# A change to a kernel

A Trainium2 kernel in raw Bass. Each change is traced through the code before it is run; then its result is given, and at the end why.

## The inputs

From the reference program:

~~~python
kernel_name = 'mk_flamingo_gated_d1_seqx_r4_ba1ed9'
~~~

The reference program's inputs, by name, type and shape:

~~~text
x: float32 [4, 512, 512]
fside_BxS2xS2_0: float32 [4, 512, 512]
ctx_1024: float32 [4, 512, 256]
g_xattn: float32 [1]
g_ffn: float32 [1]
L0_ffn_gate_w: float32 [16, 512]
L0_ffn_gate_b: float32 [16]
L0_ffn_w1_shared: float32 [512, 352]
L0_ffn_w2_shared: float32 [352, 512]
L0_ffn_w3_shared: float32 [512, 352]
L0_ffn_w1_routed: float32 [16, 512, 352]
L0_ffn_w2_routed: float32 [16, 352, 512]
L0_ffn_w3_routed: float32 [16, 512, 352]
~~~

## The kernel

This version passes the check below. Parts that the changes do not touch are left out, as marked.

~~~python
from contextlib import ExitStack
import concourse.bass as bass
from concourse import mybir
F32 = mybir.dt.float32
F32R = mybir.dt.float32r
BF16 = mybir.dt.bfloat16
I32 = mybir.dt.int32
U32 = mybir.dt.uint32
SIZE = {F32: 4, F32R: 4, BF16: 2, I32: 4, U32: 4}
ALU = mybir.AluOpType
ACT = mybir.ActivationFunctionType
AX = mybir.AxisListType
P = 128
TOPK = 4
QMAX = 127.0
Q_EPS = 1e-6
LN_EPS = 1e-5
ROUND = 1.5 * 2.0**23
ROWS = 4
def flamingo_moe(nc, x, w_gate_up, w_down, g_xattn, g_ffn, gate_w, gate_b, w1_shared, w2_shared,
                 w3_shared, w1_routed, w2_routed, w3_routed, out):
    B, S, D = x.shape
    I = w_down.shape[2]
    NE, _, H = w1_routed.shape
    TOK = B * S
    KC = D // P
    TT = TOK // P
    HSTEP = (H - P) // 2
    HC = [(0, HSTEP), (HSTEP, HSTEP), (2 * HSTEP, P)]
    assert S == ROWS * P and D == 4 * P and I == 2 * P and 2 * P < H < 3 * P and H % 2 == 0 and NE == 16
    TILES = (TOK * TOPK + NE * (P - 1)) // P
    CLEARS = 3 * (B - 1)
    CLEAR = (TILES + CLEARS - 1) // CLEARS
    REGION = P + TOK
    W13 = KC * 2 * H
    W2 = len(HC) * D
    ROW = D + NE
    LINEARS = {1: KC, 2: I // P}
    SCATTERS = ROWS * TOPK
    BE = ROWS * TOPK * NE
    x_rows = x.rearrange("b (r p) d -> b p r d", p=P)
    out_rows = out.rearrange("b (r p) d -> (b r) p d", p=P)
    dispatched = nc.dram_tensor("dispatched", [NE * REGION, ROW], F32, kind="Internal").ap()
    expert_out = nc.dram_tensor("expert_out", [CLEARS * CLEAR * P, D], F32, kind="Internal").ap()
    with ExitStack() as ctx:
        place = [(nc.sbuf_base + 31) // 32 * 32]
        def sb(name, shape, dt, at=None):
            n = SIZE[dt]
            for s in shape[1:]:
                n *= s
            where = place[0] if at is None else at
            if at is None:
                place[0] += (n + 31) // 32 * 32
            assert where + n <= nc.sbuf_usable_end, (name, where, n)
            return nc.alloc_sbuf_tensor_at(name, shape, dt, offset=where)
        def sem(name):
            return ctx.enter_context(nc.semaphore(name))
        bank = [ctx.enter_context(nc.psum_tensor(f"bank{i}", [P, 512], F32)) for i in range(8)]
# ... lines 59 to 83 left out
        onehot_all = sb("onehot_all", [P, TT * TOPK * NE], F32)
        row_all = sb("row_all", [P, TT * TOPK], F32)
# ... lines 86 to 158 left out
        shifted = sb("shifted", [P, TT * TOPK, NE], F32, at=shifted_at)
# ... lines 160 to 164 left out
        row_base = sb("row_base", [P, NE], F32)
        out_row_f = sb("out_row_f", [P, TT * TOPK], F32)
        out_row = sb("out_row", [P, TT * TOPK], U32)
# ... lines 168 to 205 left out
        def xn2_of(b):
            return xn2_last if b == B - 1 else xn2
        def acc_tile(t):
            return acc[:, bass.ds(t * D, D)]
        def ring13(half, slot_at, c, m):
            return half[:, bass.ds(slot_at + (c * 2 + m) * H, H)]
        def ring2(half, slot_at, c):
            return half[0:HC[c][1], bass.ds(slot_at + c * D, D)]
        STEPS = B + 3
        def parts(i):
            return i < B, 1 <= i <= B, 2 <= i <= B + 1, i >= 3
        block = ctx.enter_context(nc.Block())
        @block.sync
        def _(sp):
# ... lines 220 to 223 left out
            def load_batch(b):
                xb = x_rows[bass.ds(b, 1)].rearrange("a p r d -> (a p) r d")
                sp.dma_start(acc[:, bass.ds(b * ROWS * D, ROWS * D)].rearrange(
                    "p (r d) -> p r d", r=ROWS), xb).then_inc(s["x_loaded"], 16)
            def load_weights(b):
                src = w_gate_up[bass.ds(b, 1)].rearrange("a (r p) d -> p (a r) d", p=P)
                sp.dma_start(wa1[:, :, :], src).then_inc(s["wa1_loaded"], 16)
            def load_down(b):
                src = w_down[bass.ds(b, 1)].rearrange("a (r p) d -> p (a r) d", p=P)
                sp.dma_start(wa2[:, :, :], src).then_inc(s["wa2_loaded"], 16)
# ... lines 234 to 244 left out
            sp.dma_start(dispatched.rearrange("(e q) d -> q e d", e=NE)[0:P, :, :],
                         zero_rows[:, :].unsqueeze(1).to_broadcast([P, NE, ROW])).then_inc(
                             s["pads_written"], 16)
            sp.wait_ge(s["tables_ready"], 1)
# ... lines 249 to 251 left out
            def load_tile(t, k):
                row = sp.value_load(tab_row[0:1, bass.ds(t, 1)], min_val=0,
                                    max_val=NE * REGION - P)
                sp.dma_start(x_in[k][:, :], dispatched[bass.ds(row, P), :]).then_inc(tile_in[k], 16)
            def store_tile(t, k):
                sp.dma_start(expert_out[bass.ds(t * P, P), :], y_out[k][:, :]).then_inc(
                    y_stored[k], 16)
# ... lines 259 to 278 left out
            for k in range(2):
                sp.wait_ge(y_stored[k], 16 * ((TILES + 1 - k) // 2))
            sp.wait_ge(s["out_stored"], 16 * TT)
        @block.gpsimd
        def _(pool):
            g = nc.gpsimd
            own = [0]
            def done(ins):
                own[0] += 1
                ins.then_inc(s["pool_chain"], 1)
            def fence():
                pool.wait_ge(s["pool_chain"], own[0])
            def wait_alone():
                pool.nop(nofuse=True)
# ... lines 293 to 321 left out
            def load_hidden(m, w):
                pool.dma_start(raw13[:, :, m, :], w.rearrange("(c p) h -> p c h", p=P)).then_inc(
                    s[("raw1_in", "raw3_in")[m]], 16)
            def load_out(w2):
                pool.dma_start(raw2[0:HSTEP, 0:2, :], w2[0:2 * HSTEP, :].rearrange(
                    "(c p) n -> p c n", c=2)).then_inc(s["raw2_in"], 16)
                pool.dma_start(raw2[:, 2, :], w2[2 * HSTEP:H, :]).then_inc(s["raw2_in"], 16)
            def load_routed(e):
                def part(which):
                    w = {1: w1_routed, 3: w3_routed, 2: w2_routed}[which]
                    w = w[bass.ds(e, 1)].rearrange("a d h -> (a d) h")
                    load_out(w) if which == 2 else load_hidden(which // 2, w)
                return part
            def split_hidden(n, slot, m):
                hi, lo = (ring[:, slot * W13:(slot + 1) * W13].rearrange(
                    "p (c m h) -> p c m h", c=KC, m=2)[:, :, m, :] for ring in (ring13_hi, ring13_lo))
                pool.wait_ge(s[("hi1_in", "hi3_in")[m]], 16 * n + 16)
                g.tensor_tensor(lo, raw13[:, :, m, :], hi.bitcast(F32),
                                ALU.subtract).then_inc(s[("ready1", "ready3")[m]], 1)
            def fill(n, slot, free13, free2, load_next):
                raw_2 = raw2[:, :, :].rearrange("p c n -> p (c n)")
# ... lines 343 to 364 left out
                g.tensor_tensor(ring2_lo[:, at2:at2 + W2], raw_2,
                                ring2_hi[:, at2:at2 + W2].bitcast(F32),
                                ALU.subtract).then_inc(s["ready2"], 1)
                pool.wait_ge(s["ready2"], n + 1)
                wait_alone()
                load_next(2)
            def free():
                pass
# ... lines 373 to 375 left out
            def smoothed_weights(b, L):
                k = wide[L]
                pool.wait_ge(s[f"s_copied{L}"], b + 1)
                g.tensor_tensor(wa[L][:, :, :], wa[L][:, :, :],
                                s_row[L][:, :].unsqueeze(1).to_broadcast([P, ROWS, k]),
                                ALU.mult).then_inc(s[f"ws_ready{L}"], 1)
            def hidden_rows(b):
                pool.wait_ge(s["wsc_e1"], b + 1)
                pool.wait_ge(s["mm_e1"], ROWS * b + ROWS)
                for at, ready in ((0, "gate_half"), (I, "up_half")):
                    g.tensor_tensor(hid[:, :, at:at + I], hid[:, :, at:at + I],
                                    wscale1[:, at:at + I].unsqueeze(1).to_broadcast([P, ROWS, I]),
                                    ALU.mult).then_inc(s[ready], 1)
                pool.wait_ge(s["up_half"], b + 1)
                pool.wait_ge(s["silu_gate"], b + 1)
                g.tensor_tensor(xa2[:, :, :], hid[:, :, 0:I], hid[:, :, I:2 * I],
                                ALU.mult).then_inc(s["a_ready"], 1)
            def residual(b):
                for r in range(ROWS):
                    pool.wait_ge(s["mm_e2"], ROWS * b + r + 1)
                    t = b * ROWS + r
                    g.tensor_tensor(acc_tile(t), out2[r], acc_tile(t),
                                    ALU.add).then_inc(s["x1_done"], 1)
            def scatter(b, these):
                pool.wait_ge(s["rows_ready"], b + 1)
                for j in these:
                    g.indirect_dma_start(
                        out=dispatched, out_offset=bass.IndirectOffsetOnAxis(
                            ap=row_u[:, j:j + 1], axis=0),
                        in_=xn2_of(b)[:, j // TOPK, :], in_offset=None).then_inc(s["scattered"], 16)
# ... lines 406 to 424 left out
            pool.wait_ge(tile_in[0], 16)
            fill(2, 0, lambda: pool.wait_ge(s["sh_h"], TT), lambda: pool.wait_ge(s["sh_y"], TT),
                 load_routed(2))
            pool.wait_ge(s["tables_ready"], 1)
            def refill(n, slot, load_next):
                first = pool.value_load(tab_start[0:1, bass.ds(n - 2, 1)], min_val=0,
                                        max_val=TILES)
                fill(n, slot, lambda: pool.wait_ge(s["d_h"], first),
                     lambda: pool.wait_ge(s["d_y"], first), load_next)
# ... lines 434 to 437 left out
            def add_rows(k):
# ... lines 439 to 444 left out
                if k:
                    pool.wait_ge(s["gathered"], 16 * TT * k)
                for t in range(TT):
                    j = t * TOPK + k
                    g.indirect_dma_start(
                        out=acc_tile(t), out_offset=None, in_=expert_out,
                        in_offset=bass.IndirectOffsetOnAxis(ap=out_row[:, j:j + 1], axis=0),
                        compute_op=ALU.add).then_inc(
                            s["gathered"] if k < TOPK - 1 else last_gathered[t], 16)
                    if k == TOPK - 1 and t >= BEHIND:
                        store_out(t - BEHIND)
            BEHIND = 3
            def store_out(t):
                pool.wait_ge(last_gathered[t], 16)
                pool.dma_start(out_rows[t], acc_tile(t)).then_inc(s["out_stored"], 16)
            pool.wait_ge(s["out_rows_known"], 1)
            add_rows(0)
            refill(NE, 0, lambda which: None)
# ... lines 463 to 467 left out
        def _(pe):
# ... lines 469 to 475 left out
            def hidden(x_hi, x_lo, slot_at, into1, into3, chunks=range(KC)):
                outs = (into1[:, 0:H], into3[:, 0:H])
                for c in chunks:
                    for half, w, stop in ((x_hi, ring13_hi, False), (x_hi, ring13_lo, False),
                                          (x_lo, ring13_hi, True)):
                        for m in range(2):
                            last = mm(outs[m], half[:, c * P:(c + 1) * P],
                                      ring13(w, slot_at, c, m),
                                      start=(c == 0 and half is x_hi and w is ring13_hi),
                                      stop=(c == KC - 1 and stop))
                return last
            def hidden_t(act, into):
                for c, (at, size) in enumerate(HC):
                    last = transpose(into[0:size, c * P:(c + 1) * P], act[:, at:at + size],
                                     ident[:, :])
                return last
            def project(h_hi, h_lo, slot_at, into):
                n = 0
                for c, (_, size) in enumerate(HC):
                    for half, w in ((h_hi, ring2_hi), (h_hi, ring2_lo), (h_lo, ring2_hi)):
                        last = mm(into[:, :], half[0:size, c * P:(c + 1) * P],
                                  ring2(w, slot_at, c), start=(n == 0), stop=(n == 8))
                        n += 1
                return last
            def rows_t(tile, into, c, w):
                for r in range(ROWS):
                    last = transpose(into[:, r * P:(r + 1) * P], tile[:, r, c * P:(c + 1) * P],
                                     ident[:, :])
                return last
            def spread(into, column, chunks):
                for c in range(chunks):
                    last = transpose(into[:, c * P:(c + 1) * P],
                                     column[:, c:c + 1].to_broadcast([P, P]), ident[:, :])
                return last
            def c1(t, r):
                if r:
                    pe.wait_ge(s["sh_prod"], t)
                pe.wait_ge(s["xn2_lo"], t + 1)
                hidden(xt_hi[:, r, :], xt_lo[:, r, :], 0, bank[4], bank[5]).then_inc(s["sh_h"], 1)
            def c2(t, r):
                pe.wait_ge(s["sh_prod"], t + 1)
                if r:
                    pe.wait_ge(s["sh_lo"], t)
                hidden_t(h3[r % 2], bank[6]).then_inc(s["sh_t"], 1)
            def c3(t, r):
                pe.wait_ge(s["sh_lo"], t + 1)
                if r:
                    pe.wait_ge(s["sh_y_e"], t)
                project(ht_hi[r % 2], ht_lo[r % 2], 0, bank[7]).then_inc(s["sh_y"], 1)
            def w_columns(b, L):
                pe.wait_ge(s[f"wa{L}_loaded"], 16 * b + 16)
                if L == 1:
                    if b == 0:
                        pe.wait_ge(s["gate_lo_ready"], 1)
                    else:
                        pe.wait_ge(s["mm_e1"], ROWS * b)
                elif b:
                    pe.wait_ge(s["mm_e2"], ROWS * b)
                for c in range(LINEARS[L]):
# ... lines 535 to 537 left out
            def x_columns(b, L):
                if L == 1:
                    pe.wait_ge(s["xn_ready"], ROWS * b + ROWS)
                else:
                    pe.wait_ge(s["a_ready"], b + 1)
                chunks = LINEARS[L]
                for c in range(chunks):
                    if c < 2:
                        pe.wait_ge(s[f"w_max{L}"], chunks * (b + 1) - 1 + c)
                    else:
                        pe.wait_ge(s[f"x_max{L}"], chunks * b + c - 1)
                    rows_t(xa[L], bank[2 * (L - 1) + c % 2], c, 0).then_inc(s[f"x_t{L}"], 1)
            def smoothing(b, L):
                pe.wait_ge(s[f"smooth{L}"], b + 1)
                for j in (1, 0):
                    spread(bank[2 * (L - 1) + j], small[L]["smooth"][:, j, :],
                           LINEARS[L]).then_inc(s[f"bc{L}"], 1)
            def quantised_t(b, L):
                pairs = LINEARS[L] // 2
                n = 0
                for q, ready, t_done in ((wq[L], f"wq_ready{L}", f"wq_t{L}"),
                                         (xq[L], f"xq_ready{L}", f"xq_t{L}")):
                    pe.wait_ge(s[ready], b + 1)
                    for j in range(pairs):
                        into = bank[2 * (L - 1) + n % 2][:, :].bitcast(BF16)
                        if n >= 2:
                            pe.wait_ge(s[f"wq_e{L}"], 2 * b + j + 1)
                        for i in range(2):
                            for r in range(ROWS):
                                at = (2 * j + i) * P
                                last = transpose(into[:, (i * ROWS + r) * P:(i * ROWS + r + 1) * P],
                                                 q[:, r, at:at + P], ident_b[:, :])
                        last.then_inc(s[t_done], 1)
                        n += 1
            def quantised_mm(b, L):
                pairs = LINEARS[L] // 2
                even, odd = bank[2 * (L - 1)], bank[2 * (L - 1) + 1]
                pe.wait_ge(s[f"xq_e{L}" if pairs == 2 else f"wq_e{L}"], pairs * b + 1)
                spread(even, small[L]["q_scale"][:, 1, :], ROWS).then_inc(s[f"wsc{L}"], 1)
                for r in range(ROWS):
                    if r == 0:
                        pe.wait_ge(s[f"xq_e{L}"], pairs * b + pairs)
                        pe.wait_ge(s[f"wq_e{L}"], pairs * b + pairs)
                    elif r == 1:
                        pe.wait_ge(s[f"wsc_e{L}"], b + 1)
                    else:
                        pe.wait_ge(s[f"mm_e{L}"], ROWS * b + r - 1)
                    for c in range(LINEARS[L]):
                        last = mm((even if r % 2 else odd)[:, :], xq_t[L][:, c, r * P:(r + 1) * P],
                                  wq_t[L][:, c, :], start=(c == 0), stop=(c == LINEARS[L] - 1))
                    last.then_inc(s[f"mm{L}"], 1)
            def normed_t(b):
                if b:
                    pe.wait_ge(s["sh_prod"], ROWS * b)
                for r in range(ROWS):
                    pe.wait_ge(s["xn2_ready"], ROWS * b + r + 1)
                    if r >= 2:
                        pe.wait_ge(s["xn2_lo"], ROWS * b + r - 1)
                    for c in range(KC):
                        last = transpose(bank[4 + r % 2][:, c * P:(c + 1) * P],
                                         xn2_of(b)[:, r, c * P:(c + 1) * P], ident[:, :])
                    last.then_inc(s["xn2_t"], 1)
            def router(b):
                pe.wait_ge(s["xn2_lo"], ROWS * b + ROWS)
                n = 0
                for c in range(KC):
                    for xh, gh in ((xt_hi, gate_hi), (xt_lo, gate_hi), (xt_hi, gate_lo)):
                        last = mm(bank[4][0:NE, :], gh[:, c, :], xh[:, :, c * P:(c + 1) * P],
                                  start=(n == 0), stop=(n == 3 * KC - 1))
                        n += 1
                last.then_inc(s["logits_by_expert"], 1)
            def logits_by_token(b):
                pe.wait_ge(s["logits_copied"], b + 1)
                for r in range(ROWS):
                    last = transpose(beside[:, r * NE:(r + 1) * NE],
                                     logits_t[:, r * P:(r + 1) * P], ident[0:NE, 0:NE])
                last.then_inc(s["logits"], 1)
            def tokens_before(b):
                pe.wait_ge(s["taken_ready"], b + 1)
                for r in range(ROWS + 1):
                    into = beside[:, r * NE:(r + 1) * NE]
                    for q in range(min(r + 1, ROWS)):
                        last = mm(into, (before_b if q == r else ones_b)[:, :],
                                  taken[:, q * NE:(q + 1) * NE], start=(q == 0),
                                  stop=(q == min(r, ROWS - 1)))
                last.then_inc(s["prefix"], 1)
            for i in range(STEPS):
                first, second, shared, late = parts(i)
                b = i - 2
                t = b * ROWS
                if second:
                    w_columns(i - 1, 2)
                if first:
                    w_columns(i, 1)
                if late:
                    c3(t - 3, 1)
                    c1(t - 2, 2)
                if second:
                    x_columns(i - 1, 2)
                if late:
                    c1(t - 1, 3)
                if first:
                    x_columns(i, 1)
                if i == B + 1:
                    normed_t(b)
                if late:
                    c2(t - 2, 2)
                    c2(t - 1, 3)
                if shared and i <= B:
                    normed_t(b)
                if late:
                    c3(t - 2, 2)
                if shared:
                    router(b)
                if second:
                    smoothing(i - 1, 2)
                if first:
                    smoothing(i, 1)
                if late:
                    c3(t - 1, 3)
                if shared:
                    logits_by_token(b)
                    if b == 0:
                        pe.wait_ge(s["ready2"], 1)
                    c1(t, 0)
                if second:
                    quantised_t(i - 1, 2)
                if shared:
                    tokens_before(b)
                    c1(t + 1, 1)
                if second:
                    quantised_mm(i - 1, 2)
                if first:
                    quantised_t(i, 1)
                if shared:
                    pe.wait_ge(s["rows_ready"], b + 1)
                    c2(t, 0)
                    c2(t + 1, 1)
                if first:
                    quantised_mm(i, 1)
                if shared:
                    c3(t, 0)
            pe.wait_ge(s["tables_ready"], 1)
            hbank = [(bank[4], bank[5]), (bank[0], bank[1])]
            def load_t(t, k):
                pe.wait_ge(tile_in[k], 16 * (t // 2 + 1) if isinstance(t, int) else t * 8 + 16 - 8 * k)
                for c in range(KC):
                    last = transpose(bank[2 + k][:, c * P:(c + 1) * P],
                                     x_in[k][:, c * P:(c + 1) * P], ident[:, :])
                last.then_inc(s["xr_t"], 1)
            def tile_step(t, k):
                fixed = isinstance(t, int)
                slot_at = None
                if not fixed or t < TILES:
                    need = pe.value_load(tab_need[0:1, bass.ds(t, 1)], min_val=0,
                                         max_val=NE + 1)
                    slot_at = pe.value_load(tab_slot[0:1, bass.ds(t, 1)], min_val=0,
                                            max_val=1) * W13
                    pe.wait_ge(s["ready3"], need)
                    pe.wait_ge(s["xr_lo_s"], t + 1)
                    if not fixed or t >= 2:
                        pe.wait_ge(s["d_prod"], t - 1)
                    hidden(xr_hi[k], xr_lo[k], slot_at, *hbank[k], chunks=range(KC // 2))
                if not fixed or t >= 1:
                    pe.wait_ge(s["d_act"], t)
                    if not fixed or t >= 2:
                        pe.wait_ge(s["d_lo"], t - 1)
                    hidden_t(h3[1 - k], bank[6]).then_inc(s["d_t"], 1)
                if not fixed or t < TILES:
                    hidden(xr_hi[k], xr_lo[k], slot_at, *hbank[k],
                           chunks=range(KC // 2, KC)).then_inc(s["d_h"], 1)
                if not fixed or t + 1 < TILES:
                    load_t(t + 1, 1 - k)
                if not fixed or t >= 1:
                    slot = pe.value_load(tab_slot[0:1, bass.ds(t - 1, 1)], min_val=0, max_val=1)
                    need = pe.value_load(tab_need[0:1, bass.ds(t - 1, 1)], min_val=0,
                                         max_val=NE + 1)
                    pe.wait_ge(s["ready2"], need)
                    pe.wait_ge(s["d_lo"], t)
                    if not fixed or t >= 2:
                        pe.wait_ge(s["d_y_e"], t - 1)
                    project(ht_hi[1 - k], ht_lo[1 - k], slot * W2, bank[7]).then_inc(s["d_y"], 1)
# ... lines 720 to 728 left out
        def _(act):
            def copy(out, in_):
                return nc.scalar.activation(out, in_, ACT.Copy)
# ... lines 732 to 737 left out
            def norm(b, n):
                act.wait_ge(s[f"ln_var{n}"], b + 1)
                nc.scalar.activation(small[n]["std"][:, :], small[n]["mean_var"][:, :, 1],
                                     ACT.Sqrt, bias=eps_ln[:, :]).then_inc(s[f"ln_std{n}"], 1)
            def smooth_root(b, L):
                act.wait_ge(s[f"ratio{L}"], b + 1)
                nc.scalar.activation(small[L]["ratio"][:, :], small[L]["ratio"][:, :],
                                     ACT.Sqrt).then_inc(s[f"s_raw{L}"], 1)
            def copy_s(b, L):
                act.wait_ge(s[f"bc{L}"], 2 * b + 2)
                copy(s_row[L][:, :], bank[2 * (L - 1)][:, 0:wide[L]]).then_inc(
                    s[f"s_copied{L}"], 1)
            def over_scales(b, L):
                act.wait_ge(s[f"scales{L}"], b + 1)
                for w, t, ready in ((1, wa[L], f"wt{L}"), (0, xa[L], f"xs{L}")):
                    for r in range(ROWS):
                        last = nc.scalar.activation(t[:, r, :], t[:, r, :], ACT.Copy,
                                                    scale=small[L]["q_inv"][:, w, r:r + 1])
                    last.then_inc(s[ready], 1)
            def quantised_copies(b, L):
                pairs = LINEARS[L] // 2
                n = 0
                for dst, t_done, t_read in ((wq_t[L], f"wq_t{L}", f"wq_e{L}"),
                                            (xq_t[L], f"xq_t{L}", f"xq_e{L}")):
                    for j in range(pairs):
                        act.wait_ge(s[t_done], pairs * b + j + 1)
                        copy(dst[:, 2 * j:2 * j + 2, :].rearrange("p c t -> p (c t)"),
                             bank[2 * (L - 1) + n % 2][:, :].bitcast(BF16)).then_inc(s[t_read], 1)
                        n += 1
            def weight_scales(b, L):
                act.wait_ge(s[f"wsc{L}"], b + 1)
                if L == 1:
                    copy(wscale1[:, :], bank[0][:, :]).then_inc(s["wsc_e1"], 1)
                else:
                    nc.scalar.activation(wscale2[:, :], bank[2][:, :], ACT.Copy,
                                         scale=gates[:, 0:1]).then_inc(s["wsc_e2"], 1)
            def first_out(b):
                for r in range(ROWS):
                    act.wait_ge(s["mm1"], ROWS * b + r + 1)
                    nc.scalar.activation(hid[:, r, :], bank[1 - r % 2][:, :], ACT.Copy,
                                         scale=small[1]["q_scale"][:, 0, r:r + 1]).then_inc(
                                             s["mm_e1"], 1)
            def silu_gate(b):
                act.wait_ge(s["gate_half"], b + 1)
                nc.scalar.activation(hid[:, :, 0:I], hid[:, :, 0:I], ACT.Silu).then_inc(
                    s["silu_gate"], 1)
            def normed_halves(b):
                for r in range(ROWS):
                    act.wait_ge(s["xn2_t"], ROWS * b + r + 1)
                    copy(xt_hi[:, r, :], bank[4 + r % 2][:, :]).then_inc(s["xn2_hi"], 1)
            def copy_logits(b):
                act.wait_ge(s["logits_by_expert"], b + 1)
                copy(logits_t[:, :], bank[4][0:NE, :]).then_inc(s["logits_copied"], 1)
            def scores(b):
                act.wait_ge(s["logits"], b + 1)
                nc.scalar.activation(score[:, :], beside[:, 0:ROWS * NE], ACT.Exp,
                                     scale=-1.0).then_inc(s["exp_ready"], 1)
            def a1(t, r):
                act.wait_ge(s["sh_h"], t + 1)
                nc.scalar.activation(h1[r % 2][:, :], bank[4][:, 0:H], ACT.Silu).then_inc(
                    s["sh_h1"], 1)
            def a2(t, r):
                act.wait_ge(s["sh_t"], t + 1)
                copy(ht_hi[r % 2][:, :], bank[6][:, 0:len(HC) * P]).then_inc(s["sh_hi"], 1)
            expert_rows = expert_out.rearrange("(n t p) d -> n p t d", t=CLEAR, p=P)
            def clear_results(n):
                act.dma_start(expert_rows[bass.ds(n, 1)].rearrange("n p t d -> p (n t) d"),
                              zero_rows[:, 0:D].unsqueeze(1).to_broadcast([P, CLEAR, D])).then_inc(
                                  s["cleared"], 16)
            norm(0, 1)
# ... lines 808 to 856 left out
            def tile_step(t, k):
                fixed = isinstance(t, int)
                if not fixed or t >= 1:
                    act.wait_ge(s["d_t"], t)
                    copy(ht_hi[1 - k][:, :], bank[6][:, 0:len(HC) * P]).then_inc(s["d_hi"], 1)
                if not fixed or t < TILES:
                    act.wait_ge(s["d_h"], t + 1)
                    copy(h1[k][:, :], [bank[4], bank[0]][k][:, 0:H]).then_inc(s["d_h1"], 1)
                if not fixed or t + 1 < TILES:
                    act.wait_ge(s["xr_t"], t + 2)
                    copy(xr_hi[1 - k][:, :], bank[3 - k][:, :]).then_inc(s["xr_hi_s"], 1)
                if not fixed or t < TILES:
                    act.wait_ge(s["d_prod"], t + 1)
                    nc.scalar.activation(h3[k][:, :], h1[k][:, :], ACT.Silu).then_inc(
                        s["d_act"], 1)
# ... lines 872 to 882 left out
        def _(dve):
            v = nc.vector
            chain = {"n": 0}
            def step(ins):
                chain["n"] += 1
                ins.then_inc(s["dve_chain"], 1)
            def settle():
                dve.wait_ge(s["dve_chain"], chain["n"])
            def link(ins):
                step(ins)
                settle()
            dve.wait_ge(s["gate_hi_ready"], 1)
            v.tensor_tensor(gate_lo[:, :, :].rearrange("p c e -> p (c e)"), bank[0][:, 0:KC * NE],
                            gate_hi[:, :, :].rearrange("p c e -> p (c e)").bitcast(F32),
                            ALU.subtract).then_inc(s["gate_lo_ready"], 1)
            link(v.memset(bank[6][:, 0:3 * P], 0.0))
            def norm_stats(b, n):
                m = small[n]
                for r in range(ROWS):
                    last = v.bn_stats(m["stats"][:, r, :], acc_tile(b * ROWS + r))
                link(last)
                for r in range(ROWS):
                    last = v.bn_aggr(m["mean_var"][:, r, :], m["stats"][:, r, :])
                last.then_inc(s[f"ln_var{n}"], 1)
            def norm(b, n, dst, ready):
                m = small[n]
                dve.wait_ge(s[f"ln_std{n}"], b + 1)
                link(v.reciprocal(m["rstd"][:, :], m["std"][:, :]))
                for r in range(ROWS):
                    v.tensor_scalar(dst[:, r, 0:D], acc_tile(b * ROWS + r), m["mean_var"][:, r, 0:1],
                                    m["rstd"][:, r:r + 1], ALU.subtract, ALU.mult).then_inc(
                                        s[ready], 1)
            def column_max(b, which, L):
                for c in range(LINEARS[L]):
                    dve.wait_ge(s[f"{which}_t{L}"], LINEARS[L] * b + c + 1)
                    j = {"x": 0, "w": 1}[which]
                    v.tensor_reduce(small[L]["amax"][:, j, c:c + 1],
                                    bank[2 * (L - 1) + c % 2][:, :], AX.X, ALU.max,
                                    apply_absolute_value=True).then_inc(s[f"{which}_max{L}"], 1)
            def smoothing(b, L):
                m = small[L]
                dve.wait_ge(s[f"w_max{L}"], LINEARS[L] * (b + 1))
                dve.wait_ge(s[f"x_max{L}"], LINEARS[L] * (b + 1))
                link(v.tensor_scalar(m["amax"][:, :, :], m["amax"][:, :, :], Q_EPS, None, ALU.max))
                link(v.reciprocal(m["amax"][:, 1, :], m["amax"][:, 1, :]))
                v.tensor_tensor(m["ratio"][:, :], m["amax"][:, 0, :], m["amax"][:, 1, :],
                                ALU.mult).then_inc(s[f"ratio{L}"], 1)
            def smoothed(b, L):
                m = small[L]
                dve.wait_ge(s[f"s_raw{L}"], b + 1)
                link(v.tensor_scalar(m["smooth"][:, 0, :], m["ratio"][:, :], Q_EPS, None, ALU.max))
                v.reciprocal(m["smooth"][:, 1, :], m["smooth"][:, 0, :]).then_inc(
                    s[f"smooth{L}"], 1)
            def smooth_and_scale(b, L):
                k, m = wide[L], small[L]
                dve.wait_ge(s[f"bc{L}"], 2 * b + 1)
                link(v.tensor_tensor(xa[L][:, :, :], xa[L][:, :, :],
                                     bank[2 * L - 1][:, 0:k].unsqueeze(1).to_broadcast(
                                         [P, ROWS, k]), ALU.mult))
                step(v.tensor_reduce(m["row_max"][:, 0, :], xa[L][:, :, :], AX.X, ALU.max,
                                     apply_absolute_value=True))
                dve.wait_ge(s[f"ws_ready{L}"], b + 1)
                link(v.tensor_reduce(m["row_max"][:, 1, :], wa[L][:, :, :], AX.X, ALU.max,
                                     apply_absolute_value=True))
                link(v.tensor_scalar(m["q_scale"][:, :, :], m["row_max"][:, :, :], Q_EPS,
                                     1.0 / QMAX, ALU.max, ALU.mult))
                v.reciprocal(m["q_inv"][:, :, :], m["q_scale"][:, :, :]).then_inc(
                    s[f"scales{L}"], 1)
            def quantise(b, L, which):
                t, q, scaled, ready = {"w": (wa[L], wq[L], f"wt{L}", f"wq_ready{L}"),
                                       "x": (xa[L], xq[L], f"xs{L}", f"xq_ready{L}")}[which]
                dve.wait_ge(s[scaled], b + 1)
                link(v.tensor_scalar(t[:, :, :], t[:, :, :], -QMAX, ROUND, ALU.max, ALU.add))
                v.tensor_scalar(q[:, :, :], t[:, :, :], ROUND, QMAX, ALU.subtract,
                                ALU.min).then_inc(s[ready], 1)
            def second_out(b):
                dve.wait_ge(s["wsc_e2"], b + 1)
                for r in range(ROWS):
                    dve.wait_ge(s["mm2"], ROWS * b + r + 1)
                    if b and r == 0:
                        dve.wait_ge(s["x1_done"], ROWS * b)
                    v.scalar_tensor_tensor(out2[r], bank[3 - r % 2][:, :],
                                           small[2]["q_scale"][:, 0, r:r + 1], wscale2[:, :],
                                           ALU.mult, ALU.mult).then_inc(s["mm_e2"], 1)
            def normed(b):
                dve.wait_ge(s["x1_done"], ROWS * b + ROWS)
                if 0 < b < B - 1:
                    dve.wait_ge(s["scattered"], 16 * SCATTERS * b)
                norm_stats(b, 2)
                norm(b, 2, xn2_of(b), "xn2_ready")
            def low_halves(b):
                for r in range(ROWS):
                    dve.wait_ge(s["xn2_hi"], ROWS * b + r + 1)
                    v.tensor_tensor(xt_lo[:, r, :], bank[4 + r % 2][:, :],
                                    xt_hi[:, r, :].bitcast(F32), ALU.subtract).then_inc(
                                        s["xn2_lo"], 1)
            def sh_product(t, r):
                dve.wait_ge(s["sh_h1"], t + 1)
                v.tensor_tensor(h3[r % 2][:, :], h1[r % 2][:, :], bank[5][:, 0:H],
                                ALU.mult).then_inc(s["sh_prod"], 1)
            def sh_low(t, r):
                dve.wait_ge(s["sh_hi"], t + 1)
                v.tensor_tensor(ht_lo[r % 2][:, :], bank[6][:, 0:len(HC) * P],
                                ht_hi[r % 2][:, :].bitcast(F32), ALU.subtract).then_inc(
                                    s["sh_lo"], 1)
            def sh_add(t, r):
                dve.wait_ge(s["sh_y"], t + 1)
                v.scalar_tensor_tensor(acc_tile(t), bank[7][:, :], gates[:, 1:2], acc_tile(t),
                                       ALU.mult, ALU.add).then_inc(s["sh_y_e"], 1)
            def choose(b):
                dve.wait_ge(s["exp_ready"], b + 1)
                by_expert = score[:, :].rearrange("p (r e) -> p r e", r=ROWS)
                link(v.tensor_scalar(score[:, :], score[:, :], 1.0, None, ALU.add))
                link(v.reciprocal(score[:, :], score[:, :]))
                link(v.tensor_tensor(by_expert, by_expert,
                                     bias_e[:, :].unsqueeze(1).to_broadcast([P, ROWS, NE]),
                                     ALU.add))
                for r in range(ROWS):
                    step(v.max(top8[:, r, :], by_expert[:, r, :]))
                settle()
                for r in range(ROWS):
                    step(v.max_index(top8_at[:, r, :], top8[:, r, :], by_expert[:, r, :]))
                settle()
                link(v.tensor_copy(top_at[:, :].rearrange("p (r k) -> p r k", r=ROWS),
                                   top8_at[:, :, 0:TOPK]))
                link(v.tensor_tensor(
                    onehot[:, :].rearrange("p (j e) -> p j e", e=NE),
                    iota_e[:, :].unsqueeze(1).to_broadcast([P, ROWS * TOPK, NE]),
                    top_at[:, :].unsqueeze(2).to_broadcast([P, ROWS * TOPK, NE]),
                    ALU.is_equal))
                with nc.allow_low_precision("zeros and ones"):
                    v.tensor_reduce(
                        taken[:, :].rearrange("p (r e) -> p r e", r=ROWS),
                        onehot[:, :].rearrange("p (r k e) -> p r e k", r=ROWS, k=TOPK),
                        AX.X, ALU.add).then_inc(s["taken_ready"], 1)
                link(v.tensor_reduce(total4[:, :], top8[:, :, 0:TOPK], AX.X, ALU.add))
            def place_rows(b):
                by_expert = score[:, :].rearrange("p (r e) -> p r e", r=ROWS)
                by_taken = taken[:, :].rearrange("p (r e) -> p r e", r=ROWS)
                dve.wait_ge(s["taken_ready"], b + 1)
                link(v.reciprocal(total4[:, :], total4[:, :]))
                link(v.tensor_tensor(weight[:, :, :], by_expert,
                                     total4[:, :].unsqueeze(2).to_broadcast([P, ROWS, NE]),
                                     ALU.mult))
                link(v.tensor_tensor(weight[:, :, :], weight[:, :, :], by_taken, ALU.mult))
                step(v.tensor_scalar(xn2_of(b)[:, :, D:ROW], weight[:, :, :], gates[:, 1:2], None,
                                     ALU.mult))
                link(v.tensor_tensor_scan(rank[:, :], not_first[:, :, :].rearrange(
                    "p r e -> p (r e)"), taken[:, :], 0.0, ALU.mult, ALU.add))
                link(v.tensor_tensor(rank[:, :], rank[:, :], taken[:, :], ALU.mult))
                shape = [P, ROWS, TOPK, NE]
                link(v.tensor_tensor(
                    onehot[:, :].rearrange("p (r k e) -> p r k e", r=ROWS, k=TOPK),
                    rank[:, :].rearrange("p (r e) -> p r e", r=ROWS).unsqueeze(2).to_broadcast(
                        shape),
                    iota_k[:, :].unsqueeze(1).unsqueeze(3).to_broadcast(shape), ALU.is_equal))
                step(v.tensor_copy(onehot_all[:, bass.ds(b * BE, BE)], onehot[:, :]))
                dve.wait_ge(s["prefix"], b + 1)
                link(v.tensor_tensor(pos[:, :].rearrange("p (r e) -> p r e", r=ROWS),
                                     beside[:, 0:ROWS * NE].rearrange("p (r e) -> p r e", r=ROWS),
                                     next_row[:, :].unsqueeze(1).to_broadcast([P, ROWS, NE]),
                                     ALU.add))
                step(v.tensor_tensor(next_row[:, :], next_row[:, :],
                                     beside[:, ROWS * NE:(ROWS + 1) * NE], ALU.add))
                step(v.tensor_tensor(
                    picked[:, :].rearrange("p (r k e) -> p r k e", r=ROWS, k=TOPK),
                    onehot[:, :].rearrange("p (r k e) -> p r k e", r=ROWS, k=TOPK),
                    pos[:, :].rearrange("p (r e) -> p r e", r=ROWS).unsqueeze(2).to_broadcast(
                        shape), ALU.mult))
                settle()
                link(v.tensor_reduce(row_f[:, :],
                                     picked[:, :].rearrange("p (j e) -> p j e", e=NE),
                                     AX.X, ALU.add))
                if b:
                    dve.wait_ge(s["scattered"], 16 * SCATTERS * b)
                v.tensor_copy(row_u[:, :], row_f[:, :]).then_inc(s["rows_ready"], 1)
                link(v.tensor_copy(row_all[:, bass.ds(b * ROWS * TOPK, ROWS * TOPK)],
                                   row_f[:, :]))
            def tables():
                link(v.tensor_tensor(count[:, :], next_row[:, :], first_row[:, :], ALU.subtract))
                link(v.tensor_scalar(tiles_i[:, :], count[:, :], float(P - 1), None, ALU.add))
                link(v.tensor_scalar(tiles_i[:, :], tiles_i[:, :], 7, None,
                                     ALU.arith_shift_right))
                link(v.tensor_scalar(tiles_f[:, :], tiles_i[:, :], 1.0, None, ALU.max))
                link(v.tensor_tensor_scan(tile_end[:, :], one_e[:, :], tiles_f[:, :], 0.0, ALU.mult,
                                          ALU.add))
                link(v.tensor_tensor(tile_start[:, :], tile_end[:, :], tiles_f[:, :], ALU.subtract))
                link(v.tensor_copy(tab_start[:, :], tile_start[0:1, :]))
                link(v.tensor_scalar(tab_stored[:, 0, :], tile_end[0:1, :], 1.0, None, ALU.add))
                link(v.tensor_copy(tab_stored[:, 1, :], tile_end[0:1, :]))
                link(v.tensor_scalar(tab_stored[:, :, :], tab_stored[:, :, :], 1, 4,
                                     ALU.arith_shift_right, ALU.logical_shift_left))
                link(v.scalar_tensor_tensor(row_base[:, :], tile_end[:, :], -float(P),
                                            next_row[:, :], ALU.mult, ALU.add))
                row3 = [1, TILES, NE]
                link(v.tensor_tensor(begun[:, :, :], tile_start[0:1, :].unsqueeze(1).to_broadcast(row3),
                                     iota_t[:, :].unsqueeze(2).to_broadcast(row3), ALU.is_le))
                link(v.tensor_reduce(tile_expert[:, :], begun[:, :, :], AX.X, ALU.add))
            def more_tables():
                row3 = [1, TILES, NE]
                link(v.tensor_tensor(begun[:, :, :], begun[:, :, :],
                                     row_base[0:1, :].unsqueeze(1).to_broadcast(row3), ALU.mult))
                link(v.tensor_reduce(tile_base[:, :], begun[:, :, :], AX.X, ALU.max))
                link(v.tensor_scalar(tab_need[:, :], tile_expert[:, :], 1.0, None, ALU.add))
                link(v.tensor_scalar(tab_expert[:, :], tile_expert[:, :], 1.0, None, ALU.subtract))
                link(v.tensor_copy(tab_slot[:, :], tile_expert[:, :]))
                link(v.tensor_scalar(tab_slot[:, :], tab_slot[:, :], 1, None, ALU.bitwise_and))
                link(v.tensor_scalar(last_tile[:, :], next_row[0:1, NE - 1:NE], float(P), None,
                                     ALU.subtract))
                link(v.scalar_tensor_tensor(tile_base[:, :], iota_t[:, :], float(P),
                                            tile_base[:, :], ALU.mult, ALU.add))
                v.tensor_scalar(tab_row[:, :], tile_base[:, :], last_tile[:, :], None,
                                ALU.min).then_inc(s["tables_ready"], 1)
            dve.wait_ge(s["gates_ready"], 1)
            dve.wait_ge(s["consts"], 1)
            dve.wait_ge(s["x_loaded"], 16)
            norm_stats(0, 1)
            norm(0, 1, xa1, "xn_ready")
            for i in range(STEPS):
                first, second, shared, late = parts(i)
                b = i - 2
                t = b * ROWS
                linears = [2] * second + [1] * first
                if second:
                    column_max(i - 1, "w", 2)
                if late:
                    sh_add(t - 4, 0)
                if i == STEPS - 1:
                    tables()
                if first:
                    column_max(i, "w", 1)
                if shared:
                    normed(b)
                if late:
                    sh_add(t - 3, 1)
                    sh_product(t - 2, 2)
                if i == STEPS - 1:
                    more_tables()
                if second:
                    column_max(i - 1, "x", 2)
                if late:
                    sh_product(t - 1, 3)
                if first:
                    column_max(i, "x", 1)
                if i == B + 1:
                    low_halves(b)
                if late:
                    sh_low(t - 2, 2)
                    sh_low(t - 1, 3)
                if shared and i <= B:
                    low_halves(b)
                for L in linears:
                    smoothing(i + 1 - L, L)
                for L in linears:
                    smoothed(i + 1 - L, L)
                if late:
                    sh_add(t - 2, 2)
                if second:
                    smooth_and_scale(i - 1, 2)
                if first:
                    smooth_and_scale(i, 1)
                if late:
                    sh_add(t - 1, 3)
                if i == B + 1:
                    choose(b)
                if shared:
                    sh_product(t, 0)
                if second:
                    quantise(i - 1, 2, "w")
                    quantise(i - 1, 2, "x")
                if shared and i <= B:
                    choose(b)
                if first:
                    quantise(i, 1, "w")
                if shared:
                    place_rows(b)
                if first:
                    quantise(i, 1, "x")
                if second:
                    second_out(i - 1)
                if i + 1 < B:
                    dve.wait_ge(s["x_loaded"], 16 * (i + 2))
                    norm_stats(i + 1, 1)
                if shared:
                    sh_product(t + 1, 1)
                    sh_low(t, 0)
                    sh_low(t + 1, 1)
                if i + 1 < B:
                    norm(i + 1, 1, xa1, "xn_ready")
            link(v.tensor_tensor(
                shifted[:, :, :], onehot_all[:, :].rearrange("p (j e) -> p j e", e=NE),
                row_base[:, :].unsqueeze(1).to_broadcast([P, TT * TOPK, NE]), ALU.mult))
            link(v.tensor_reduce(out_row_f[:, :], shifted[:, :, :], AX.X, ALU.add))
            link(v.tensor_tensor(out_row_f[:, :], row_all[:, :], out_row_f[:, :], ALU.subtract))
            v.tensor_copy(out_row[:, :], out_row_f[:, :]).then_inc(s["out_rows_known"], 1)
            def wait_alone():
                dve.nop(nofuse=True)
            def low_rows(t, k):
                expert = dve.value_load(tab_expert[0:1, bass.ds(t, 1)], min_val=0, max_val=NE - 1)
                dve.wait_ge(s["xr_hi_s"], t + 1)
                v.tensor_tensor(xr_lo[k][:, :], bank[2 + k][:, :], xr_hi[k][:, :].bitcast(F32),
                                ALU.subtract).then_inc(s["xr_lo_s"], 1)
                v.tensor_copy(tile_weight[:, bass.ds(t, 1)],
                              x_in[k][:, bass.ds(expert + D, 1)]).then_inc(s["weight_picked"], 1)
            def tile_step(t, k):
                fixed = isinstance(t, int)
                if not fixed or t >= 1:
                    dve.wait_ge(s["d_hi"], t)
                    v.tensor_tensor(ht_lo[1 - k][:, :], bank[6][:, 0:len(HC) * P],
                                    ht_hi[1 - k][:, :].bitcast(F32), ALU.subtract).then_inc(
                                        s["d_lo"], 1)
                if not fixed or t < TILES:
                    dve.wait_ge(s["d_h1"], t + 1)
                    v.tensor_tensor(h1[k][:, :], h1[k][:, :], [bank[5], bank[1]][k][:, 0:H],
                                    ALU.mult).then_inc(s["d_prod"], 1)
                if not fixed or t + 1 < TILES:
                    low_rows(t + 1, 1 - k)
                if not fixed or t >= 1:
                    dve.wait_ge(s["d_y"], t)
                    if not fixed or t >= 3:
                        dve.wait_ge(y_stored[1 - k], (t + (k - 2)) * 8)
                    dve.wait_ge(s["weight_picked"], t)
                    wait_alone()
                    v.tensor_scalar(y_out[1 - k][:, :], bank[7][:, :],
                                    tile_weight[:, bass.ds(t - 1, 1)], None, ALU.mult).then_inc(
                                        s["d_y_e"], 1)
            low_rows(0, 0)
            for t in range(3):
                tile_step(t, t % 2)
            with dve.Fori(3, TILES - 2, 2) as t:
                tile_step(t, 1)
                tile_step(t + 1, 0)
            for t in range(3 + 2 * len(range(3, TILES - 2, 2)), TILES + 1):
                tile_step(t, t % 2)
_INS = ["x", "fside_BxS2xS2_0", "ctx_1024", "g_xattn", "g_ffn", "L0_ffn_gate_w", "L0_ffn_gate_b",
        "L0_ffn_w1_shared", "L0_ffn_w2_shared", "L0_ffn_w3_shared", "L0_ffn_w1_routed",
        "L0_ffn_w2_routed", "L0_ffn_w3_routed"]
_OUTS = [((4, 512, 512), "float32")]
def kernel(**inputs):
    import numpy as _np
    import concourse.bacc as _bacc
    from concourse import mybir as _mybir
    from concourse.bass_utils import run_bass_kernel_spmd as _run
    nc = _bacc.Bacc("TRN2", target_bir_lowering=False, num_devices=1)
    arrays, args = {}, []
    for name in _INS:
        a = _np.ascontiguousarray(inputs[name])
        arrays[f"in_{name}_dram"] = a
        args.append(nc.dram_tensor(f"in_{name}_dram", a.shape, _mybir.dt.from_np(a.dtype),
                                   kind="ExternalInput").ap())
    for i, (shape, dtype) in enumerate(_OUTS):
        args.append(nc.dram_tensor(f"out_{i}_dram", shape, _mybir.dt.from_np(_np.dtype(dtype)),
                                   kind="ExternalOutput").ap())
    flamingo_moe(nc, *args)
    r = _run(nc, [arrays], core_ids=[0])
    return r.results[0]["out_0_dram"]
~~~

## The check

Each version is built for the chip and then run in the instruction-level simulator with its race detector on. The run must end, and the outputs must be finite and agree with the reference within bounds. A version can fail by a data race, a semaphore race, a deadlock, NaN or inf, wrong values, a read of memory that it has not written, or a refusal by the build. The simulator fills memory that was never written with NaN and refuses most reads of bytes that still belong to an earlier tile.

## Change 1, to the kernel above

~~~diff
--- before.py
+++ after.py
@@ -653,7 +653,7 @@
                     smoothing(i - 1, 2)
                 if first:
                     smoothing(i, 1)
-                if late:
+                if late and i <= B:
                     c3(t - 1, 3)
                 if shared:
                     logits_by_token(b)
@@ -664,6 +664,9 @@
                     quantised_t(i - 1, 2)
                 if shared:
                     tokens_before(b)
+                if i == B + 1:
+                    c3(t - 1, 3)
+                if shared:
                     c1(t + 1, 1)
                 if second:
                     quantised_mm(i - 1, 2)
@@ -1135,16 +1138,18 @@
                     smoothing(i + 1 - L, L)
                 for L in linears:
                     smoothed(i + 1 - L, L)
+                if i == B + 1:
+                    choose(b)
                 if late:
                     sh_add(t - 2, 2)
                 if second:
                     smooth_and_scale(i - 1, 2)
                 if first:
                     smooth_and_scale(i, 1)
-                if late:
+                if i == B + 1:
+                    place_rows(b)
+                elif late:
                     sh_add(t - 1, 3)
-                if i == B + 1:
-                    choose(b)
                 if shared:
                     sh_product(t, 0)
                 if second:
@@ -1154,7 +1159,9 @@
                     choose(b)
                 if first:
                     quantise(i, 1, "w")
-                if shared:
+                if i == B + 1:
+                    sh_add(t - 1, 3)
+                elif shared:
                     place_rows(b)
                 if first:
                     quantise(i, 1, "x")
@@ -1169,12 +1176,6 @@
                     sh_low(t + 1, 1)
                 if i + 1 < B:
                     norm(i + 1, 1, xa1, "xn_ready")
-            link(v.tensor_tensor(
-                shifted[:, :, :], onehot_all[:, :].rearrange("p (j e) -> p j e", e=NE),
-                row_base[:, :].unsqueeze(1).to_broadcast([P, TT * TOPK, NE]), ALU.mult))
-            link(v.tensor_reduce(out_row_f[:, :], shifted[:, :, :], AX.X, ALU.add))
-            link(v.tensor_tensor(out_row_f[:, :], row_all[:, :], out_row_f[:, :], ALU.subtract))
-            v.tensor_copy(out_row[:, :], out_row_f[:, :]).then_inc(s["out_rows_known"], 1)
             def wait_alone():
                 dve.nop(nofuse=True)
             def low_rows(t, k):
@@ -1207,6 +1208,12 @@
                                     tile_weight[:, bass.ds(t - 1, 1)], None, ALU.mult).then_inc(
                                         s["d_y_e"], 1)
             low_rows(0, 0)
+            link(v.tensor_tensor(
+                shifted[:, :, :], onehot_all[:, :].rearrange("p (j e) -> p j e", e=NE),
+                row_base[:, :].unsqueeze(1).to_broadcast([P, TT * TOPK, NE]), ALU.mult))
+            link(v.tensor_reduce(out_row_f[:, :], shifted[:, :, :], AX.X, ALU.add))
+            link(v.tensor_tensor(out_row_f[:, :], row_all[:, :], out_row_f[:, :], ALU.subtract))
+            v.tensor_copy(out_row[:, :], out_row_f[:, :]).then_inc(s["out_rows_known"], 1)
             for t in range(3):
                 tile_step(t, t % 2)
             with dve.Fori(3, TILES - 2, 2) as t:
~~~

### Trace

1. Hunks in order.
   - PE: `if late:` before `c3(t - 1, 3)` becomes `if late and i <= B:`. This touches bank 7 and `sh_y`.
   - PE: after `tokens_before(b)`, a new `if i == B + 1: c3(t - 1, 3)`; `c1(t + 1, 1)` gets its own `if shared`.
   - DVE: at `i == B + 1`, `choose(b)` moves ahead of `sh_add(t - 2, 2)`.
   - DVE: `sh_add(t - 1, 3)` becomes the `elif late` arm behind `if i == B + 1: place_rows(b)`.
   - DVE: the later `place_rows(b)` becomes the `elif shared` arm behind `if i == B + 1: sh_add(t - 1, 3)`.
   - DVE: the `shifted` / `out_row` block moves behind `low_rows(0, 0)`.

2. Constants: `_OUTS` gives B=4, S=512, so TT=16 and `STEPS = B + 3` = 7, i = 0..6. From `parts`: first is 0..3, second 1..4, shared 2..5, late 3..6. With `t = (i - 2) * 4`: i=3 gives t=4, i=4 gives 8, i=5 gives 12, i=6 gives 16.

3. DVE order at i=5 (b=3, t=12): does early `choose(3)` wait on something that PE now issues later? It waits `exp_ready` ≥ 4, fed from `logits`. PE issues `logits_by_token(3)` after `c3(10, 2)`, which waits `sh_lo` ≥ 11 and `sh_y_e` ≥ 10. `sh_low(10, 2)` and `sh_add(9, 1)` both precede `choose` on DVE. PE does not hold the logits back. The order of `scores` on ACT is in lines left out.

4. `place_rows(3)` now comes before `sh_product(12, 0)`. It waits `prefix` ≥ 4, which `tokens_before(3)` gives after `taken_ready` ≥ 4 from `choose(3)`. PE's preceding `c1(12, 0)` has r=0 and skips its `sh_prod` wait. It also waits `scattered` ≥ 16·16·3 = 768, for scatters of earlier batches, whose Pool calls are left out. No cycle appears in the printed lines.

5. Bank 7 at i=5: `c3(11, 3)` waits `sh_lo` ≥ 12 and `sh_y_e` ≥ 11. `sh_add(10, 2)` supplies the eleventh `sh_y_e` before `place_rows`. Then `sh_add(11, 3)` waits `sh_y` ≥ 12. Could `c3(12, 0)`, which has no `sh_y_e` wait, overwrite bank 7 early? It waits `sh_lo` ≥ 13, incremented by `sh_low(12, 0)`, which stands after `sh_add(11, 3)` on DVE. The Trainium skill calls the VectorE queue strict FIFO, so the order stands.

6. Now count the calls of `c3(t - 1, 3)`, whose old condition was `late`, four trips. New calls: i=3 gives `c3(7, 3)`; i=4 gives `c3(11 - 4 + 0 ...)`, to be computed properly in the next step.

7. Correction of step 6: with t=4, i=3 gives `c3(3, 3)`; with t=8, i=4 gives `c3(7, 3)`; with t=12, i=5 gives `c3(11, 3)` through the new line. At i=6, `late` is true but `i <= B` is 6 ≤ 4, false, and `i == B + 1` is 6 == 5, false. `c3(15, 3)` is issued nowhere.

8. Does another line supply that `sh_y`? It is incremented in `c3` only: r=0 from `c3(t, 0)` at i=2..5, r=1 from `c3(t - 3, 1)` and r=2 from `c3(t - 2, 2)` at i=3..6, four each, twelve. With three r=3 calls the total is 15. The left-out PE lines 720-728 follow the routed tile step, beyond the waits below.

9. DVE at i=6: `if i == B + 1` is false, so `elif late: sh_add(t - 1, 3)` runs as `sh_add(15, 3)`, with `dve.wait_ge(s["sh_y"], t + 1)`, that is 16. DVE stops there for ever. `tables()` and `more_tables()` stand earlier, so `tables_ready` does rise and PE reaches its routed part. `tile_step(0, 0)` there waits `xr_lo_s` ≥ 1, from `low_rows(0, 0)`, which DVE never reaches. Pool's `fill(2, ...)` also carries a wait for `sh_y` at TT = 16; the body of `fill` is partly left out.

10. The moved `shifted` block lies behind the stuck wait, as does `out_rows_known`. Whether `shifted_at` overlaps what `low_rows(0, 0)` writes is decided by lines left out, and no schedule reaches it.

11. Ranking: the certain fault is the missing sixteenth `sh_y`, on every schedule, before any routed tile is computed. The reordering at i=5 shows no race or cycle in printed lines. Forecast: the run hangs with DVE at `sh_y` ≥ 16 and the count at 15.

Verdict before the run: it deadlocks (chance of passing: 2 in 100).

### Result

The version failed with a data race.

~~~text
PsumBankConflict: PSUM bank conflict (core 0): PE WRITE(bank6) and the earlier DVE READ(bank6) both use PSUM bank 6, partitions 0-31, and nothing orders them: the earlier instruction is DVE instruction #419 and engine PE is only synchronized with DVE instructions through #418.
Prior Instruction I-5292 : DVE TensorTensor wait:S[s_sh_hi]>=12 out=[dt.float32r@ht_lo1_97_set:[[384, 128], [1, 384]]] in=[dt.float32@bank6_set:[[512, 128], [1, 384]], dt.float32@ht_hi1_95_set:[[384, 128], [1, 384]]] op=AluOpType.subtract  update:S[s_sh_lo]++1
Current Instruction I-2674 :  PE Matmult wait:S[s_logits_copied]>=4 out=[dt.float32@bank6_set+384:[[512, 128], [1, 16]]] in=[dt.float32@ident_49_set:[[128, 16], [1, 16]], dt.float32@logits_t_73_set:[[512, 16], [1, 128]]] start_tensor_calc=True stop_tensor_calc=True is_transpose=True tile_size=(32, 128) tile_position=(0, 0) 
~~~

## Trying a fix

The PE write is a transpose in `logits_by_token(3)` (`s_logits_copied` >= 4) into `beside`, which starts at column 384 of bank 6. The unordered DVE read, waiting for `s_sh_hi` >= 12, is `sh_low(11, 3)` at i=5. Columns differ; the bank does not. Formerly `c3(11, 3)` stood before `logits_by_token(3)` and its `sh_lo` >= 12 covered that read. The change moved it behind `tokens_before(3)`; `c3(10, 2)` leaves only `sh_lo` >= 11. A repair needs the wait for `t` = 12 before the logits, without moving `c3` back. Steps 7 to 9 hold too: `late and i <= B` drops `c3(15, 3)` at i=6, leaving `sh_y` at 15. The condition must exclude only i=5. Both places are one branch, so one edit mends both.

~~~diff
--- before.py
+++ after.py
@@ -654,6 +654,8 @@
                 if first:
                     smoothing(i, 1)
-                if late and i <= B:
+                if late and i != B + 1:
                     c3(t - 1, 3)
+                elif i == B + 1:
+                    pe.wait_ge(s["sh_lo"], t)
                 if shared:
                     logits_by_token(b)
~~~

At i=5 the wait for 12 orders the logits after `sh_low(11, 3)`, which precedes `choose(3)` on DVE, so it adds no cycle. At i=6 `c3(15, 3)` returns, making sixteen `sh_y` increments. The main risk is the moved `shifted` block: after `low_rows(0, 0)` it may overlap routed work, and `shifted_at` is in left-out lines. A pass is likelier than not. Chance of passing: 77 in 100.

The patched version passed the check.

The pass confirms that the patched branch is sufficient; the patched version was not run on a chip. It cures the race and issues the missing `c3(15, 3)`, which no run tested alone. The unsafe overlap, of `logits_by_token(3)` with `sh_low(11, 3)`, is given up; `c3(11, 3)` stays behind `tokens_before(3)`. The moved `shifted` block, the forecast's main risk, passed unchanged.

## Why change 1 failed

The rule that decides the case is in the message and in the Trainium skill's PSUM page: a TensorE write and a VectorE access must not be in one bank and quadrant at the same time, whichever bytes they touch. Before the change the opening wait of the moved c3 kept them apart. A chip would be harmed where they overlap in time: `PSUM_COLLISION`, status 1004 and wrong data read (not run).

The trace in hindsight. Step 3 asked only whether PE holds the logits back for too long ("PE does not hold the logits back"). It never asked what had been holding them. Step 5 followed the moved c3 through bank 7 alone, so its `sh_lo` wait was not listed as protection for bank 6, and the words "shows no race" in step 11 were false.

The definition of `beside` is left out, but the printed code points to its bank. Eight [P, 512] F32 banks fill PSUM. Banks 0 to 5 and 7 are written or read in full width by printed lines, and bank 6 is used only up to `len(HC) * P` = 384. Only there do the 80 columns of `beside` find room that no printed line uses for anything else, next to the region that `sh_low` reads.

Steps 7 to 9 were right that change 1 never issues `c3(15, 3)`. That hang lies at i=6, behind the race at i=5, so ranking it first was wrong. The patched version does not have it: `late and i != B + 1` is true at i=6.

To carry over. When a block moves later on one engine, list every wait inside it and check each instruction it used to precede for memory that those waits protected. In PSUM that means the whole bank and quadrant, disjoint columns included.
